# A change to a kernel

A Trainium2 kernel in raw Bass. Each change is traced through the code before it is run; then its result is given, and at the end why.

## The inputs

From the reference program:

~~~python
kernel_name = 'mk_conv_preact_d2_conv_nchw768_32eb48'
~~~

The reference program's inputs, by name, type and shape:

~~~text
x: float32 [2, 768, 64, 64]
L0_conv_in_proj_w: float32 [1536, 768]
L0_conv_conv_w: float32 [1536, 1, 3, 3]
L0_conv_conv_b: float32 [1536]
L0_conv_x_proj_w: float32 [56, 1536]
L0_conv_dt_w: float32 [1, 1536, 48]
L0_conv_dt_b: float32 [1, 1536]
L0_conv_A_log: float32 [1, 1536, 4]
L0_conv_D_param: float32 [1, 1536]
L0_conv_ln_g: float32 [1536]
L0_conv_ln_b: float32 [1536]
L0_conv_out_proj_w: float32 [768, 1536]
L1_conv_W_qkv: float32 [768, 768]
L1_conv_W_out: float32 [768, 768]
L1_conv_temp: float32 [12, 1]
~~~

## The kernel

This version passes the check below. Parts that the changes do not touch are left out, as marked.

~~~python
from contextlib import ExitStack
import concourse.bass as bass
from concourse import mybir
from concourse.alu_op_type import AluOpType as ALU
F32 = mybir.dt.float32
F32R = mybir.dt.float32r
ACT = mybir.ActivationFunctionType
AX = mybir.AxisListType
P = 128
EXPSET = "natural_log_exp_and_others"
SPSET = "softplus"
def wait(eng, sem, value):
    if value > 0:
        eng.wait_ge(sem, value)
def mean_var(vec, v, nc, s, sums, squares, n, own, tmp, shift_scale, shift_bias):
    m, q, r, d = (tmp[:, i:i + 1] for i in range(8, 12))
    nc.vector.reduce_sum(m, sums, AX.X).then_inc(s, 1)
    nc.vector.reduce_sum(q, squares, AX.X).then_inc(s, 1)
    nc.vector.reciprocal(r, shift_scale).then_inc(s, 1)
    vec.wait_ge(s, v + 3)
    nc.vector.tensor_scalar(own[:, 0:1], m, 1.0 / n, None, ALU.mult).then_inc(s, 1)
    nc.vector.tensor_scalar(q, q, r, 1.0 / n, ALU.mult, ALU.mult).then_inc(s, 1)
# ... lines 23 to 31 left out
MV = 10
# ... lines 33 to 61 left out
    def tensor_steps(v0, p0, a0):
        pe.wait_ge(v, v0 + 1)
        nc.tensor.matmul(psum[:, 0:1], quad, own[:, 0:1], start=True, stop=True).then_inc(p, 1)
        pe.wait_ge(v, v0 + 5)
        nc.tensor.matmul(psum[:, 1:2], quad, dev, start=True, stop=True).then_inc(p, 1)
    def scalar_steps(v0, p0, a0):
        act.wait_ge(v, v0 + 6)
        nc.scalar.activation(lg, var_g, ACT.Ln).then_inc(a, 1)
        act.wait_ge(a, a0 + 1)
        nc.scalar.activation(half, lg, ACT.Exp, scale=-0.5).then_inc(a, 1)
    return vector_steps, tensor_steps, scalar_steps
GN_V, GN_P, GN_A = 11, 2, 2
def build(nc, x, win, wout, xpw, dtw, cw, cols, alog, wqkv, wo2, temp, quad_d, pick_d, sel_d, selb_d,
          ident_d, out):
    B, C, H, W = x.shape
    T = H * W
    ROWS = 8
    N = ROWS * W
    CPB = H // ROWS
    NCH = B * CPB
    XT = C // P
    K = win.shape[0]
    NT = NCH * K
    R = dtw.shape[0]
    NS = 4
    PW = W + 2
    XTR = x.rearrange("b (p t) h w -> b p t (h w)", t=XT)
    OUTR = out.rearrange("b (p t) h w -> b p t (h w)", t=XT)
    x1_d = nc.dram_tensor("x1_scratch", [B, P, XT, T], F32).ap()
    woc_d = nc.dram_tensor("wout_scratch", [XT, P, K, P], F32).ap()
    bc_d = nc.dram_tensor("bc_scratch", [NCH, 2 * NS, N], F32).ap()
    ws_d = nc.dram_tensor("wsplit_scratch", [2, XT, P, 2, C], F32).ap()
    with ExitStack() as keep:
        def sbk(name, shape):
            return keep.enter_context(nc.sbuf_tensor(name, shape, F32))
# ... lines 97 to 103 left out
        shared = dict(B=B, C=C, T=T, N=N, ROWS=ROWS, W=W, CPB=CPB, NCH=NCH, XT=XT, K=K, NT=NT, R=R, NS=NS, PW=PW,
                      XTR=XTR, OUTR=OUTR, x1_d=x1_d, woc_d=woc_d, bc_d=bc_d, ws_d=ws_d, quad=quad, gsc=gsc, gbi=gbi,
# ... lines 106 to 110 left out
def layer0(nc, g):
    (B, C, T, N, ROWS, W, CPB, NCH, XT, K, NT, R, NS, PW) = (
        g[n] for n in "B C T N ROWS W CPB NCH XT K NT R NS PW".split())
    XTR, x1_d, woc_d, bc_d = g["XTR"], g["x1_d"], g["woc_d"], g["bc_d"]
    quad, gsc, gbi, stats1, gtmp = g["quad"], g["gsc"], g["gbi"], g["stats1"], g["gtmp"]
    sum1, sq1 = g["sum1"], g["sq1"]
    DI = K * P
    with ExitStack() as ctx:
        def sb(name, shape):
            return ctx.enter_context(nc.sbuf_tensor(name, shape, F32))
        cwt = sb("conv_w", [P, K, 9])
        colt = sb("cols", [P, 5, K])
        At = sb("A", [P, K * NS])
        xpt = sb("xproj_w", [P, K, 64])
        dtt = sb("dt_w", [64 + R, DI // 2])
# ... lines 126 to 130 left out
        with ExitStack() as c0:
            NXR = 4
            xs = c0.enter_context(nc.sbuf_tensor("xstage", [P, NXR, T], F32))
            stats0 = c0.enter_context(nc.sbuf_tensor("stats0", [P, CPB * XT, 6], F32))
            wst = c0.enter_context(nc.sbuf_tensor("wstage", [P, K, C], F32))
            wsg = c0.enter_context(nc.sbuf_tensor("wscaled", [P, K, C], F32))
            avg = c0.enter_context(nc.sbuf_tensor("avg", [P, P], F32))
            swap = c0.enter_context(nc.sbuf_tensor("swap", [P, P], F32))
            pm = c0.enter_context(nc.psum_tensor("pm", [P, 2, 512], F32))
            pb = c0.enter_context(nc.psum_tensor("pb", [P, 512], F32))
            pg = c0.enter_context(nc.psum_tensor("pg", [P, 512], F32))
            s_par = c0.enter_context(nc.semaphore("s_par"))
            s_wst = c0.enter_context(nc.semaphore("s_wst"))
            s_xs = [c0.enter_context(nc.semaphore(f"s_xs{n}")) for n in range(NXR)]
            s_st = c0.enter_context(nc.semaphore("s_st"))
            s_gv = c0.enter_context(nc.semaphore("s_gv"))
            s_gp = c0.enter_context(nc.semaphore("s_gp"))
            s_ga = c0.enter_context(nc.semaphore("s_ga"))
            s_set = c0.enter_context(nc.semaphore("s_set"))
            s_wsg = c0.enter_context(nc.semaphore("s_wsg"))
            s_cm = c0.enter_context(nc.semaphore("s_colmean"))
            s_bmp = c0.enter_context(nc.semaphore("s_bmp"))
            s_cen = c0.enter_context(nc.semaphore("s_cen"))
            s_wod = c0.enter_context(nc.semaphore("s_wod"))
            s_A = c0.enter_context(nc.semaphore("s_A"))
# ... lines 156 to 162 left out
            NB = T // 512
            with nc.Block() as block:
                @block.sync
                def _(sp):
                    for dst, src in params:
                        sp.dma_start(dst, src).then_inc(s_par, 16)
                    sp.wait_ge(s_set, 4)
                    sp.dma_start(xpt[:, :, 0:R + 2 * NS], g["xpw"]).then_inc(s_par, 16)
                    sp.dma_start(wst[:], g["wout"]).then_inc(s_wst, 16)
                    for t in range(XT):
# ... lines 173 to 182 left out
                def _(vec):
# ... lines 184 to 187 left out
                    for t in range(XT):
                        if t == XT - 2:
                            vec.wait_ge(s_cm, 2)
                            vec.wait_ge(s_wsg, K)
                            for k in range(K):
# ... lines 193 to 206 left out
                def _(act):
                    nc.scalar.preload_act_table_set(EXPSET)
                    act.wait_ge(s_par, 16 * (len(params) + 1))
                    nc.scalar.activation(At[:], At[:], ACT.Exp).then_inc(s_A, 1)
                    act.wait_ge(s_A, 1)
                    nc.scalar.mul(At[:], At[:], -1.0).then_inc(s_A, 1)
                    act.wait_ge(s_wst, 16)
                    for k in range(K):
                        nc.scalar.activation(wsg[:, k, :], wst[:, k, :], ACT.Copy,
                                             scale=lng[:, k:k + 1]).then_inc(s_wsg, 1)
                    norm_scalar(0, 0, 0)
                @block.tensor
                def _(pe):
                    pe.wait_ge(s_set, 1)
                    pe.wait_ge(s_wsg, K)
                    for h in range(2):
                        for k in range(K):
                            last = nc.tensor.matmul(pm[:, h, 0:H2], avg[:], wsg[:, k, h * H2:(h + 1) * H2],
                                                    start=(k == 0), stop=(k == K - 1))
                        last.then_inc(s_cm, 1)
                    for m in range(XT):
                        for k in range(K):
# ... lines 229 to 232 left out
        NW, NO, NV, NX, NG, ND = 2, 2, 3, 2, 3, 5
        NU = 3 * K + 4
        HALF = K // 2
        WV = sb("win_v", [P, NW * XT * P + NV * (ROWS + 2) * PW])
        WR = WV[:, 0:NW * XT * P].rearrange("p (s t q) -> p s t q", s=NW, t=XT)
        OR = sb("wout_ring", [P, NO, HALF, P])
        VS = WV[:, NW * XT * P:].rearrange("p (s r w) -> p s r w", s=NV, r=ROWS + 2)
        HA = sb("halo", [P, K, 2, W])
        UY = sb("uy", [P, NU, N])
        BB = sb("B_bc", [P, NS, N])
        CB = sb("C_bc", [P, NS, N])
        XN = sb("xn", [P, XT, N + W])
        XR = sb("x_res", [P, NX, N])
        G = sb("g_ring", [P, NG, NS, N])
        DL = sb("delta", [P, ND, N])
        DU = sb("du", [P, N])
        SQ = sb("sq", [P, 2, N])
        LS = sb("ln_sums", [P, N])
        CT = sb("conv_part", [P, 2, N])
        RS = sb("ln_rstd", [P, N])
        XD = sb("x_dbl", [P, N])
        JK = ctx.enter_context(nc.sbuf_tensor("sq_out", [P, N], mybir.dt.bfloat16))
        ST = sb("state", [P, K, NS])
        def ps(name, shape):
            return ctx.enter_context(nc.psum_tensor(name, shape, F32))
        p_in, p_cv, p_ln, p_op = (ps("p_" + n, [P, N]) for n in "in cv ln op".split())
        p_dt, p_da = ps("p_dt", [P, 2, N]), ps("p_da", [P, 2, N])
        p_sq, p_y = (p_ln[0:32, :], p_ln[32:64, :]), (p_ln[64:96, :], p_ln[96:P, :])
        def sem(name):
            return ctx.enter_context(nc.semaphore(name))
# ... lines 263 to 269 left out
        (s_xn, s_inp, s_row, s_rowev, s_vev, s_hin, s_hout, s_tap0, s_tap, s_silu, s_xp, s_xd, s_dt,
         s_delta, s_du, s_dbu, s_da, s_scan, s_scp, s_cm, s_skip,
         s_ns2, s_y, s_sq, s_ln, s_ls, s_mean, s_msq, s_e2, s_var, s_vare, s_lv, s_rs0, s_nt,
         s_rstd, s_op, s_ov, s_bn, s_pad, s_zero, s_oa, s_xe, s_xf, s_ct, s_conv) = (sem("q_" + n) for n in (
# ... lines 274 to 277 left out
        L_CONV, S_SP, L_CH, L_SCAN, L_Y, L_SQ = 2, 15, 16, 17, 18, 19
        NSP = 4
        S_XP, S_LN, S_OP = (13, 13, 14), 31, 31
        S_OV = S_OP + 2
        CL = NCH - 1
        S_PAIR = K * CL + L_SQ
        SLOTS = K * CL + S_LN + 3
        s_wol, s_opl, s_xll, s_xsl = sem("q_wol"), sem("q_opl"), sem("q_xll"), sem("q_xsl")
        WOA = XN[:].rearrange("p t n -> p (t n)")[:, 0:2 * K * P].rearrange("p (m k q) -> p m k q", m=2, k=K)
        WOB = WV[:, 0:2 * K * P].rearrange("p (m k q) -> p m k q", m=2, k=K)
        def tile(S, lag):
            i = S - lag
            return i if 0 <= i < NT else None
        def group_at(S):
            q, r = divmod(S - S_SP, NSP)
            return q if r == 0 and 0 <= q < NT // NSP else None
        def norms_before(S):
            return min(max((S - 2 - S_LN) // K + 1, 0), NCH)
        def deltas_by(S):
            return min(max(NSP * ((S - S_SP) // NSP + 1), 0), NT)
        def chunk_at(S, rel):
            c, r = divmod(S - rel, K)
            return c if r == 0 and 0 <= c < NCH else None
        def half_at(S):
            c, e = divmod(S - S_OP, K)
            return (c, *divmod(e, 2)) if 0 <= c < CL else (None, None, None)
        def out_at(S, rel):
            r, odd = divmod(S - rel, 2)
            return r if not odd and 0 <= r < XT * CL else None
# ... lines 307 to 309 left out
        NPIECE = CPB * XT
        S_NORM1 = NPIECE // 2 + 1
        def stage(n):
            return UY[:, NU - 4 + n % 4, :]
        def houts(i):
            if i < 0:
                return 0
            b, r = divmod(i, CPB * K)
            return b * (CPB - 1) * K + min(r + 1, (CPB - 1) * K)
        def hins(i):
            b, r = divmod(i, CPB * K)
            return b * (CPB - 1) * K + max(r - K + 1, 0)
        def zeros(i):
            b, r = divmod(i, CPB * K)
            return 2 * NV * b + min(r + 1, NV) + min(max(r + 1 - (CPB - 1) * K, 0), NV)
        def first_rows(i):
            b, r = divmod(i, CPB * K)
            return b * K + min(r + 1, K)
        def cols_of(c):
            k = c % CPB
            lo = 0 if k == 0 else (ROWS * k + 1) * W
            hi = T if k == CPB - 1 else (ROWS * (k + 1) + 1) * W
            return lo, hi
        def ucol(i):
            return UY[:, i % NU, :]
        TAPS = [(dy, dx) for dy in range(3) for dx in range(3) if (dy, dx) not in ((1, 1), (2, 1), (2, 2))]
        def last_bank(m):
            return (p_in[:], p_cv[:], p_dt[:, 0, :], p_dt[:, 1, :], p_op[:], p_ln[:])[m]
        def last_x(m):
            return UY[:, 32 + m, :]
        def norm_bank(c):
            return p_da[:] if c == CL else p_dt[:]
        def win_view(i, dy, dx):
            return VS[:, i % NV, dy:dy + ROWS, dx:dx + W]
        def rows(ap):
            return ap.rearrange("p (r w) -> p r w", w=W)
        def load_x(eng, c):
            lo, hi = cols_of(c)
            wait(eng, s_inp, K * c)
            eng.dma_start(XN[:, :, 0:hi - lo], XTR[c // CPB, :, :, lo:hi]).then_inc(s_xin, 16)
        with nc.Block() as block:
            @block.sync
            def _(sp):
                def load_win(i):
                    if i < NT:
                        wait(sp, s_inp, i - NW + 1)
                        sp.dma_start(WR[:, i % NW], g["win"][i % K]).then_inc(s_win[i % NW], 16)
                def load_wout(e):
                    if e < 2 * XT * CL + 4:
                        wait(sp, s_op, e - NO + 1)
                        m, h = divmod(e % (2 * XT), 2)
                        if e >= 2 * XT * CL:
                            m += XT - 2
                        sp.dma_start(OR[:, e % NO], woc_d[m, :, h * HALF:(h + 1) * HALF, :])\
                          .then_inc(s_wor[e % NO], 16)
# ... lines 365 to 367 left out
                for S in range(SLOTS):
# ... lines 369 to 397 left out
                    if c is not None:
                        sp.wait_ge(s_xd, c + 1)
                        sp.dma_start(bc_d[c], XD[R:R + 2 * NS, :]).then_inc(s_bw, 16)
                        sp.wait_ge(s_bw, 16 * (c + 1))
                        wait(sp, s_dbu, K * c)
                        sp.dma_start(BB[:].rearrange("p n t -> p (n t)"),
                                     bc_d[c, 0:NS].rearrange("n t -> (n t)").partition_broadcast(P))\
                          .then_inc(s_b, 16)
                    c = chunk_at(S, 16)
                    if c is not None:
                        for h in range(2):
                            wait(sp, s_cm, NS * K * c - 2 + 2 * h)
                            sp.dma_start(CB[:, 2 * h:2 * h + 2].rearrange("p n t -> p (n t)"),
                                         bc_d[c, NS + 2 * h:NS + 2 * h + 2].rearrange("n t -> (n t)")
                                         .partition_broadcast(P)).then_inc(s_c[h], 16)
                    if S == NT + 2:
# ... lines 414 to 432 left out
            def _(pe):
                def delta_pair(i, S):
                    pe.wait_ge(s_xd, i // K + 1)
                    wait(pe, s_delta, i)
                    wait(pe, s_var, norms_before(S))
                    wait(pe, s_rstd, norms_before(S))
                    for h in range(2):
                        jj = (i % K) // 2
                        nc.tensor.matmul(p_dt[:, h, :], dtt[64 * h:64 * h + R, jj * P:(jj + 1) * P],
                                         XD[64 * h:64 * h + R, :], start=True, stop=True).then_inc(s_dt, 1)
                def first_row(i):
                    pe.wait_ge(s_win[i % NW], 16 * (i // NW + 1))
                    pe.wait_ge(s_xn, i // K + 1)
                    wait(pe, s_vev, i)
                    wait(pe, s_hout, houts(i - 1))
                    for t in range(XT):
                        last = nc.tensor.matmul(p_in[:, 0:W], WR[:, i % NW, t, :], XN[:, t, 0:W],
                                                start=(t == 0), stop=(t == XT - 1))
                    last.then_inc(s_row, 1)
# ... lines 452 to 469 left out
                def fold_xproj(c):
                    pe.wait_ge(s_xe, c + 1)
                    nc.tensor.matmul(p_dt[:, 1, :], fold[:], XD[:], start=True, stop=True).then_inc(s_xf, 1)
                def out_proj(c, m, ks):
                    h = ks[0] // HALF
                    r = c * XT + m
                    e = 2 * r + h
                    if ks[0] == 0:
                        wait(pe, s_ov, r)
                    pe.wait_ge(s_wor[e % NO], 16 * (e // NO + 1))
                    for k in ks:
                        last = nc.tensor.matmul(p_op[:], OR[:, e % NO, k - h * HALF, :], ucol(c * K + k),
                                                start=(k == 0), stop=(k == K - 1))
                    if ks[-1] % HALF == HALF - 1:
                        last.then_inc(s_op, 1)
# ... lines 485 to 502 left out
                def last_out_proj(m):
                    for h in range(2):
                        e = 2 * XT * CL + 2 * (m - 4) + h
                        pe.wait_ge(s_wor[e % NO], 16 * (e // NO + 1))
                        for k in range(h * HALF, (h + 1) * HALF):
                            last = nc.tensor.matmul(last_bank(m), OR[:, e % NO, k - h * HALF, :], ucol(K * CL + k),
                                                    start=(k == 0), stop=(k == K - 1))
                        last.then_inc(s_op, 1)
                for S in range(SLOTS):
                    if S == S_NORM1:
                        norm1_tensor(0, 0, 0)
                    group = group_at(S)
                    new = tile(S, 0)
                    to_fold = chunk_at(S, S_XP[2] + 1)
                    within = new is not None and (new // K) % CPB > 0
# ... lines 518 to 521 left out
                    if group is not None:
                        delta_pair(NSP * group, S)
                    i = tile(S, L_SQ)
                    if i is not None and i % 2:
                        c, j = divmod(i, K)
# ... lines 527 to 547 left out
                    if c is not None:
                        pe.wait_ge(s_ls, c + 1)
                        pe.wait_ge(s_delta, deltas_by(S))
                        if c == CL:
                            pe.wait_ge(s_cm, NS * NT)
                        nc.tensor.matmul(norm_bank(c)[:, 0, :], pick[64:P, :], LS[64:P, :], start=True, stop=True)\
                          .then_inc(s_mean, 1)
# ... lines 555 to 575 left out
                pe.wait_ge(s_ov, XT * CL)
                last_out_proj(4)
                last_out_proj(5)
            @block.scalar
            def _(act):
                nc.scalar.preload_act_table_set(EXPSET)
                act.wait_ge(s_pad, 1)
                def load_norm(c):
                    lo, hi = cols_of(c)
                    act.wait_ge(s_xin, 16 * (c + 1))
                    b = c // CPB
                    o = XN[:, :, 0:hi - lo]
                    nc.scalar.activation(o, o, ACT.Identity, bias=gbi[:, b:b + 1], scale=gsc[:, b:b + 1])\
                      .then_inc(s_xn, 1)
                def decay(i, n):
                    j = i % K
                    act.wait_ge(s_delta, i + 1)
                    wait(act, s_cm, NS * i + n - 1)
                    nc.scalar.activation(p_da[:, n % 2, :], DL[:, i % ND, :], ACT.Exp,
                                         scale=At[:, j * NS + n:j * NS + n + 1]).then_inc(s_da, 1)
                def product(i, n):
                    wait(act, s_conv, 2 * (i - 1) + n + 1)
                    nc.scalar.activation(rows(CT[:, n]), win_view(i, 2, 1 + n), ACT.Copy,
                                         scale=cwt[:, i % K, 7 + n:8 + n]).then_inc(s_ct, 1)
                def row_out(i):
                    wait(act, s_tap, len(TAPS) * (i - NV + 1))
                    wait(act, s_ct, 2 * (i - NV + 1))
                    act.wait_ge(s_row, first_rows(i))
                    nc.scalar.activation(VS[:, i % NV, 1, 1:1 + W], p_in[:, 0:W], ACT.Copy).then_inc(s_rowev, 1)
                def softplus(i):
                    act.wait_ge(s_dt, i + 1)
                    if i >= ND:
                        act.wait_ge(s_du, i - ND + 1)
                        act.wait_ge(s_da, NS * (i - ND + 1))
                    nc.scalar.activation(DL[:, i % ND, :], p_dt[:, i % 2, :], ACT.Softplus,
                                         bias=dtb[:, i % K:i % K + 1]).then_inc(s_delta, 1)
                def evacuate(i):
                    c, j = divmod(i, K)
                    k = c % CPB
                    wait(act, s_tap, len(TAPS) * (i - NV + 1))
                    wait(act, s_ct, 2 * (i - NV + 1))
                    if k > 0:
                        act.wait_ge(s_hout, houts(i - K))
                        nc.scalar.activation(VS[:, i % NV, 0:2, 1:1 + W], HA[:, j], ACT.Copy)\
                          .then_inc(s_hin, 1)
                    act.wait_ge(s_inp, i + 1)
                    nr = ROWS - 1 if k == CPB - 1 else ROWS
                    nc.scalar.activation(VS[:, i % NV, 2:2 + nr, 1:1 + W], rows(p_in[:, 0:nr * W]), ACT.Copy)\
                      .then_inc(s_vev, 1)
                    if k < CPB - 1:
                        wait(act, s_hin, hins(i))
                        nc.scalar.activation(HA[:, j], rows(p_in[:, N - 2 * W:N]), ACT.Copy).then_inc(s_hout, 1)
                for S in range(SLOTS):
                    if S == S_NORM1:
                        norm1_scalar(0, 0, 0)
                    c = chunk_at(S, S_LN + 1)
                    if c is not None:
                        act.wait_ge(s_mean, c + 1)
                        act.wait_ge(s_e2, c + 1)
                        nc.scalar.activation(LS[:], norm_bank(c)[:, 0, :], ACT.Square).then_inc(s_msq, 1)
                    new = tile(S, 0)
                    if new is not None and S % K and (new // K) % CPB == 0:
                        row_out(new)
                    b = tile(S, L_CONV)
                    if b is not None:
                        j = b % K
# ... lines 642 to 646 left out
                        nc.scalar.activation(rows(p_cv[:]), win_view(b, 1, 1), ACT.Identity,
                                             bias=convb[:, j:j + 1], scale=cwt[:, j, 4:5]).then_inc(s_tap0, 1)
                    i = tile(S, L_SQ)
                    if i is not None:
                        act.wait_ge(s_y, i + 1)
                        wait(act, s_ln, 2 * (i // 2))
                        nc.scalar.activation(SQ[:, i % 2], ucol(i), ACT.Square).then_inc(s_sq, 1)
                    c = chunk_at(S, S_XP[2] + 1)
                    if c is not None:
                        act.wait_ge(s_xp, 2 * (c + 1))
                        wait(act, s_bw, 16 * c)
                        nc.scalar.activation(XD[:], p_dt[:, 0, :], ACT.Copy).then_inc(s_xe, 1)
                    if b is not None:
                        product(b, 0)
                    i = tile(S, L_SCAN)
                    if i is not None:
                        act.wait_ge(s_du, i + 1)
                        nc.scalar.activation(ucol(i), ucol(i), ACT.Copy, scale=Dp[:, i % K:i % K + 1])\
                          .then_inc(s_skip, 1)
                    if b is not None:
                        product(b, 1)
                    if i is not None:
                        decay(i, 2)
                        decay(i, 3)
                    c = chunk_at(S, S_XP[2] + 1)
                    if c is not None:
                        act.wait_ge(s_xf, c + 1)
                        nc.scalar.activation(XD[:], p_dt[:, 1, :], ACT.Copy).then_inc(s_xd, 1)
                    if S % K == 0 and S < NT:
                        load_norm(S // K)
                    c = chunk_at(S, S_LN + 1)
                    if c is not None:
                        act.wait_ge(s_vare, c + 1)
                        nb = norm_bank(c)[:, 0, :]
                        nc.scalar.activation(nb, LS[:], ACT.Ln).then_inc(s_lv, 1)
                        act.wait_ge(s_lv, c + 1)
                        nc.scalar.activation(nb, nb, ACT.Exp, scale=-0.5).then_inc(s_rs0, 1)
                    q = group_at(S)
                    if new is not None and S % K and q is None:
                        evacuate(new)
                    r = out_at(S, S_OV if S % 4 == 1 else S_OV + 1)
                    if S % 4 > 1:
                        r = None
# ... lines 690 to 697 left out
                    if S >= 6 and S % 4 == 2 and (S - 6) // 4 < NT // 4:
                        q = (S - 6) // 4
                        act.wait_ge(s_conv, 8 * (q + 1))
                        o = UY[:, 4 * q % NU:4 * q % NU + 4, :]
                        nc.scalar.activation(o, o, ACT.Silu).then_inc(s_silu, 1)
                        nc.scalar.preload_act_table_set(EXPSET)
                    q = group_at(S)
                    if q is not None:
                        nc.scalar.preload_act_table_set(SPSET)
                        softplus(NSP * q)
                        softplus(NSP * q + 1)
                        if new is not None:
                            evacuate(new)
                        softplus(NSP * q + 2)
                        softplus(NSP * q + 3)
                        nc.scalar.preload_act_table_set(EXPSET)
                    c = chunk_at(S, S_LN - 1)
                    if c is not None:
                        act.wait_ge(s_ln, K * (c + 1))
                        nc.scalar.activation(LS[:], p_ln[:], ACT.Copy).then_inc(s_ls, 1)
                    i = tile(S, L_CH)
                    if i is not None:
                        decay(i, 0)
                        decay(i, 1)
                    if new is not None and S % K == 0:
                        if (new // K) % CPB == 0:
                            row_out(new)
                        evacuate(new)
                for r in range(XT * CL, XT * NCH):
                    act.wait_ge(s_ov, r + 1)
                    wait(act, s_bn, r)
                    n = (r % XT) * CPB + CPB - 1
                    nc.scalar.activation(JK[:], last_x(r % XT), ACT.Square, bias=gbi[:, B - 1:B],
                                         scale=gsc[:, B - 1:B], accum_out=sq1[:, B - 1, n:n + 1]).then_inc(s_bn, 1)
            @block.gpsimd
            def _(pool):
                nc.gpsimd.memset(VS, 0.0).then_inc(s_pad, 1)
                pool.wait_ge(s_pad, 1)
                for S in range(SLOTS):
                    y, i = tile(S, L_Y), tile(S, L_CH)
                    if y is not None:
                        gi = G[:, y % NG]
                        pool.wait_ge(s_cm, NS * (y + 1))
                        nc.gpsimd.dma_start(gi[:, 0:2], gi[:, 2:4], accum_op=ALU.add).then_inc(s_ns1[y % NG], 16)
                    b = tile(S, L_CONV + 1)
                    if b is not None:
                        pool.wait_ge(s_ct, 2 * b + 1)
# ... lines 745 to 753 left out
                    if i is not None:
# ... lines 755 to 757 left out
                        pool.wait_ge(s_b, 16 * (c + 1))
                        nc.gpsimd.tensor_tensor(G[:, i % NG], DU[:].unsqueeze(1).broadcast_to([P, NS, N]),
                                                BB[:], ALU.mult).then_inc(s_dbu, 1)
                    if y is not None:
                        pool.wait_ge(s_ns1[y % NG], 16 * (y // NG + 1))
                        nc.gpsimd.tensor_tensor(gi[:, 0], gi[:, 0], gi[:, 1], ALU.add).then_inc(s_ns2, 1)
                    if y is not None:
                        pool.wait_ge(s_ns2, y + 1)
                        pool.wait_ge(s_skip, y + 1)
                        nc.gpsimd.tensor_tensor(ucol(y), ucol(y), gi[:, 0], ALU.add).then_inc(s_y, 1)
                    i = tile(S, 0)
                    if i is not None:
                        k, j = (i // K) % CPB, i % K
                        if j < NV and k in (0, CPB - 1):
                            wait(pool, s_tap, len(TAPS) * (i - NV + 1))
                            wait(pool, s_ct, 2 * (i - NV + 1))
                            nc.gpsimd.memset(VS[:, i % NV, 0 if k == 0 else ROWS + 1, :], 0.0).then_inc(s_zero, 1)
            @block.vector
            def _(vec):
                def scan(i, n):
                    c, j = divmod(i, K)
                    vec.wait_ge(s_dbu, i + 1)
                    vec.wait_ge(s_da, NS * i + n + 1)
                    init = 0.0
                    if c % CPB:
                        vec.wait_ge(s_scp, 2 * (i - K + 1))
                        init = ST[:, j, n:n + 1]
                    bank = p_da[:, n % 2, :]
                    nc.vector.tensor_tensor_scan(bank, bank, G[:, i % NG, n, :], init, ALU.mult, ALU.add)\
                      .then_inc(s_scan, 1)
                def keep_state(i, p):
                    vec.wait_ge(s_scan, NS * i + 2 * p + 2)
                    nc.vector.tensor_copy(ST[:, i % K, 2 * p:2 * p + 2], p_da[:, :, N - 1]).then_inc(s_scp, 1)
                def times_c(i, n):
                    vec.wait_ge(s_scan, NS * i + n + 1)
                    vec.wait_ge(s_c[n // 2], 16 * (i // K + 1))
                    nc.vector.tensor_tensor(G[:, i % NG, n], p_da[:, n % 2, :], CB[:, n], ALU.mult).then_inc(s_cm, 1)
                def tap(i, q):
                    dy, dx = TAPS[q]
                    c, j = divmod(i, K)
                    if q == 0:
                        vec.wait_ge(s_tap0, i + 1)
                    else:
                        vec.wait_ge(s_tap, len(TAPS) * i + q)
                    dst = p_cv[:]
                    if q == len(TAPS) - 1:
                        dst = ucol(i)
                        if i >= NU:
                            cf, jf = divmod(i - NU, K)
                            vec.wait_ge(s_op, 2 * XT * cf + 2 * XT - (1 if jf < HALF else 0))
                    nc.vector.scalar_tensor_tensor(rows(dst), win_view(i, dy, dx),
                                                   cwt[:, j, 3 * dy + dx:3 * dy + dx + 1],
                                                   rows(p_cv[:]), ALU.mult, ALU.add).then_inc(s_tap, 1)
                def scale_out(r):
                    vec.wait_ge(s_op, 2 * r + 2)
                    vec.wait_ge(s_rstd, r // XT + 1)
                    nc.vector.tensor_tensor(p_op[:], p_op[:], RS[:], ALU.mult).then_inc(s_oa, 1)
                def residual_add(r):
                    m = r % XT
                    vec.wait_ge(s_oa, r + 1)
                    vec.wait_ge(s_xrl[r % NX], 16 * (r // NX + 1))
                    bb, k = divmod(r // XT, CPB)
                    nc.vector.scalar_tensor_tensor(XR[:, r % NX, :], p_op[:], bm[:, m:m + 1], XR[:, r % NX, :],
                                                   ALU.add, ALU.add,
                                                   accum_out=sum1[:, bb, m * CPB + k:m * CPB + k + 1]).then_inc(s_ov, 1)
                for S in range(SLOTS):
                    for n in (2 * S - 2, 2 * S - 1):
                        if 0 <= n < NPIECE:
                            vec.wait_ge(s_xs[n % 4], 16 * (n // 4 + 1))
                            nc.vector.bn_stats(stats1[:, n, :], stage(n)).then_inc(s_st, 1)
                    if S == S_NORM1:
                        vec.wait_ge(s_st, NPIECE)
                        norm1_vector(0, 0, 0)
                    a, b, r = tile(S, L_SCAN), tile(S, L_CONV), out_at(S, S_OV)
                    if a is not None:
                        scan(a, 0)
                        scan(a, 1)
                        keep_state(a, 0)
                        times_c(a, 0)
                        times_c(a, 1)
                    c = chunk_at(S, S_LN + 1)
                    if c is not None:
                        vec.wait_ge(s_e2, c + 1)
                        vec.wait_ge(s_msq, c + 1)
                        nb = norm_bank(c)
                        nc.vector.tensor_tensor(nb[:, 1, :], nb[:, 1, :], LS[:], ALU.subtract).then_inc(s_var, 1)
                        vec.wait_ge(s_var, c + 1)
                        nc.vector.tensor_scalar(LS[:], nb[:, 1, :], 0.0, 1e-5, ALU.max, ALU.add).then_inc(s_vare, 1)
                    if r is not None:
                        scale_out(r)
                        residual_add(r)
                    if b is not None:
                        tap(b, 0)
                        tap(b, 1)
                        tap(b, 2)
                    if a is not None:
                        scan(a, 2)
                        scan(a, 3)
                        keep_state(a, 1)
                        times_c(a, 2)
                        times_c(a, 3)
                    if b is not None:
                        for n in range(3, len(TAPS)):
                            tap(b, n)
                    c = chunk_at(S, S_LN + 1)
                    if c is not None:
                        vec.wait_ge(s_rs0, c + 1)
                        nb = norm_bank(c)
                        nc.vector.tensor_tensor(RS[:], nb[:, 0, :], LS[:], ALU.mult).then_inc(s_nt, 1)
                        vec.wait_ge(s_nt, 3 * c + 1)
                        nc.vector.tensor_tensor(nb[:, 1, :], nb[:, 0, :], RS[:], ALU.mult).then_inc(s_nt, 1)
                        vec.wait_ge(s_nt, 3 * c + 2)
                        nc.vector.tensor_scalar(LS[:], nb[:, 1, :], -0.5, 1.5, ALU.mult, ALU.add).then_inc(s_nt, 1)
                        vec.wait_ge(s_nt, 3 * c + 3)
                        nc.vector.tensor_tensor(RS[:], nb[:, 0, :], LS[:], ALU.mult).then_inc(s_rstd, 1)
                def scale_last(r):
                    m = r % XT
                    if m < 4:
                        vec.wait_ge(s_opl, 2 * (m // 2) + m % 2 + 1)
                    else:
                        vec.wait_ge(s_op, 2 * XT * CL + 2 * (m - 4) + 2)
                    vec.wait_ge(s_rstd, NCH)
                    nc.vector.tensor_tensor(last_bank(m), last_bank(m), RS[:], ALU.mult).then_inc(s_oa, 1)
                def add_last(r):
                    m = r % XT
                    n = m * CPB + CPB - 1
                    vec.wait_ge(s_oa, r + 1)
                    vec.wait_ge(s_xll, 16 * XT)
                    nc.vector.scalar_tensor_tensor(last_x(m), last_bank(m), bm[:, m:m + 1], last_x(m), ALU.add, ALU.add,
                                                   accum_out=sum1[:, B - 1, n:n + 1]).then_inc(s_ov, 1)
# ... lines 888 to 890 left out
def layer1(nc, g):
    (B, C, T, N, CPB, XT) = (g[n] for n in "B C T N CPB XT".split())
# ... lines 893 to 895 left out
    NH = 12
    TB = N // P
    NR = 4
    with ExitStack() as ctx:
        def sb(name, shape, dtype=F32):
            return ctx.enter_context(nc.sbuf_tensor(name, shape, dtype))
        WX = sb("w_split", [P, XT, 2, C], F32R)
        WS = sb("wo_split", [P, 2, C], F32R)
        WR = sb("wo_raw", [P, C])
        XH = sb("x_split", [P, NR, 2, N], F32R)
        XC = sb("xc", [P, 2, XT, N])
        WW = sb("w_all", [P, XT, T])
        JK = sb("junk", [P, 2, N])
# ... lines 909 to 919 left out
        LT = sb("logits_t", [NH, N])
        PT = sb("pi_t", [NH, 2, 2, N], F32R)
        sh = sb("sh", [NH, CPB + 1])
        banks = ctx.enter_context(nc.psum_tensor("banks", [P, 8, N], F32))
# ... lines 924 to 927 left out
        def sem(name):
            return ctx.enter_context(nc.semaphore(name))
# ... lines 930 to 940 left out
        NP_ = 16 * len(params)
        NM, NF = 3, 6
        def steps(b):
            return group_norm_scale(nc.vector, nc.tensor, nc.scalar, nc, (s_gv, s_gp, s_ga),
                                    None, CPB * XT, gtmp, p_sm, quad[:], 1e-5,
                                    gsc[:, B + b:B + b + 1], gbi[:, B + b:B + b + 1])
        def wait_used(eng, h):
            if h >= 0:
                u, q = divmod(h, XT)
                if q == XT - 1:
                    eng.wait_ge(s_acc, XT * (u + 1))
                else:
                    eng.wait_ge(s_mm, (XT - 1) * u + q + 1)
        def hi(h):
            return XH[:, h % NR, 0, :]
        def lo(h):
            return XH[:, h % NR, 1, :]
        def f32(ap):
            return ap.bitcast(F32)
        with nc.Block() as block:
            @block.sync
            def _(sp):
                def store(b, k):
                    u = (2 * b + 1) * CPB + k
                    sp.wait_ge(s_ev, XT * (u + 1))
                    sp.dma_start(OUTR[b, :, :, k * N:(k + 1) * N], XC[:, k % 2]).then_inc(s_os[k % 2], 16)
                def load_weights(b, ph):
                    for q in range(XT):
                        wait_used(sp, XT * ((2 * b + ph) * CPB - 1) + q)
                        sp.dma_start(f32(WX[:, q]), ws_d[ph, q]).then_inc(s_wx[q], 16)
# ... lines 971 to 973 left out
                def load_x(b, k):
                    u = 2 * b * CPB + k
                    if k >= 2:
                        sp.wait_ge(s_lo, XT * (u - 1))
                    elif b:
                        sp.wait_ge(s_os[k], 16 * (b * CPB // 2))
                    sp.dma_start(XC[:, u % 2], x1_d[b, :, :, k * N:(k + 1) * N]).then_inc(s_xl[u % 2], 16)
# ... lines 981 to 1020 left out
                def product(b, ph, k):
                    u = (2 * b + ph) * CPB + k
                    for q in range(XT):
                        h = XT * u + q
                        if u == 0:
                            pe.wait_ge(s_wl, q + 1)
                        elif k == 0:
                            pe.wait_ge(s_wx[q], 16 * (2 * b + ph))
                        pe.wait_ge(s_lo, h + 1)
                        for m in range(XT):
                            if q == 0:
                                wait(pe, s_ev, XT * (u - 1) + m + 1)
                            cols = slice(m * P, (m + 1) * P)
                            nc.tensor.matmul(p_w[:, m, :], WX[:, q, 0, cols], hi(h), start=(q == 0), stop=False)
                            nc.tensor.matmul(p_w[:, m, :], WX[:, q, 0, cols], lo(h), start=False, stop=False)
                            last = nc.tensor.matmul(p_w[:, m, :], WX[:, q, 1, cols], hi(h),
                                                    start=False, stop=(q == XT - 1))
                            if q == XT - 1:
                                last.then_inc(s_acc, 1)
                        if q < XT - 1:
                            last.then_inc(s_mm, 1)
# ... lines 1042 to 1048 left out
                    def logits(k, tiles):
                        if k >= CPB:
                            return
                        cc = b * CPB + k
                        for t in tiles:
                            pe.wait_ge(s_w2, XT * cc + t + 1)
                            wait(pe, s_lt, cc)
                            last = nc.tensor.matmul(p_lt[0:NH, :], lsel[:, t, :], XC[:, k % 2, t, :],
                                                    start=(t == 0), stop=(t == XT - 1))
                            if t == XT - 1:
                                last.then_inc(s_lg, 1)
                    def broadcast(k, t):
                        if k < 0:
                            return
                        cc = b * CPB + k
                        n = XT * cc + t
                        pe.wait_ge(s_pl, cc + 1)
                        wait(pe, s_q, n - 1)
                        cols = slice(t * P, (t + 1) * P)
                        nc.tensor.matmul(p_pb[:, n % 2, :], selb[:, cols], PT[:, k % 2, 0, :], start=True, stop=False)
                        nc.tensor.matmul(p_pb[:, n % 2, :], selb[:, cols], PT[:, k % 2, 1, :], start=False, stop=True)\
                          .then_inc(s_pb, 1)
# ... lines 1071 to 1103 left out
            def _(act):
                nc.scalar.preload_act_table_set(EXPSET)
                act.wait_ge(s_wq, 16)
                for q in range(XT):
                    nc.scalar.activation(WX[:, q, 0, :], WW[:, q, 0:C], ACT.Copy).then_inc(s_wh, 1)
                act.wait_ge(s_par, NP_)
                nc.scalar.activation(selb[:], JK[0:NH].rearrange("p s n -> p (s n)")[:, 0:C], ACT.Copy)\
                  .then_inc(s_sel, 1)
                act.wait_ge(s_sel, 1)
                for b in range(B):
                    steps(b)[2](b * GN_V, b * GN_P, b * GN_A)
                for b in range(B):
                    act.wait_ge(s_gv, GN_V * B)
                    def squares(k, t):
                        n = XT * (b * CPB + k) + t
                        act.wait_ge(s_ev, XT * (2 * b * CPB + k) + t + 1)
                        wait(act, s_ss, n - 1)
                        nc.scalar.activation(JK[:, n % 2, :], WW[:, t, k * N:(k + 1) * N], ACT.Square,
                                             accum_out=n2[:, t, k:k + 1]).then_inc(s_ss, 1)
                    for k in range(CPB):
# ... lines 1124 to 1130 left out
                        def round_x(t):
                            wait_used(act, XT * u + t - NR)
                            nc.scalar.activation(hi(XT * u + t), XC[:, u % 2, t, :], ACT.Copy).then_inc(s_hi, 1)
                        for t in range(NR - 1):
                            round_x(t)
# ... lines 1136 to 1140 left out
                        if b == 0 and 1 <= k <= XT:
                            act.wait_ge(s_wor, 16 * k)
                            wait(act, s_wos, 16 * (k - 1))
                            nc.scalar.activation(WS[:, 0, :], WR[:], ACT.Copy).then_inc(s_oh, 1)
                    for t in range(XT):
                        squares(CPB - 1, t)
                    act.wait_ge(s_lo, XT * (2 * b + 1) * CPB)
                    def square_w(k, tiles):
                        if k >= CPB:
                            return
                        wait(act, s_lg, b * CPB + k - 1)
                        for t in tiles:
                            nc.scalar.activation(XC[:, k % 2, t, :], WW[:, t, k * N:(k + 1) * N], ACT.Square)\
                              .then_inc(s_w2, 1)
                    def keep_q(k, t):
                        if k >= 0:
                            n = XT * (b * CPB + k) + t
                            act.wait_ge(s_dn, n + 1)
                            nc.scalar.activation(WW[:, t, k * N:(k + 1) * N], JK[:, n % 2, :], ACT.Copy)\
                              .then_inc(s_qc, 1)
                    for k in range(-3, CPB):
# ... lines 1162 to 1172 left out
                        if softmax:
                            act.wait_ge(s_tp, cc + 2)
                            nc.scalar.activation(LT[:], p_pt[0:NH, :], ACT.Copy, accum_out=sh[:, k + 1:k + 2])\
                              .then_inc(s_sum, 1)
                            wait(act, s_pb, XT * cc)
                            nc.scalar.activation(PT[:, (k + 1) % 2, 0, :], p_pt[0:NH, :], ACT.Copy).then_inc(s_pt, 1)
                        square_w(k + 3, (4, 5))
                        if 0 <= k + 2 < CPB:
                            act.wait_ge(s_lg, cc + 3)
                            wait(act, s_pt, cc + 2)
                            nc.scalar.activation(LT[:], p_lt[0:NH, :], ACT.Copy).then_inc(s_lt, 1)
                        keep_q(k, 4)
                        keep_q(k, 5)
                    act.wait_ge(s_fin, NF * (b + 1))
                    act.wait_ge(s_qc, XT * CPB * (b + 1))
                    for k in range(CPB):
                        u = (2 * b + 1) * CPB + k
                        for t in range(XT):
                            wait_used(act, XT * u + t - NR)
                            nc.scalar.activation(hi(XT * u + t), WW[:, t, k * N:(k + 1) * N], ACT.Copy,
                                                 scale=small[:, 5, t:t + 1]).then_inc(s_hi, 1)
            @block.vector
# ... lines 1195 to 1206 left out
                    def keep_w(k, t):
                        n = XT * (2 * b * CPB + k) + t
                        vec.wait_ge(s_acc, n + 1)
                        if n == 0:
                            vec.wait_ge(s_wl, XT)
                        nc.vector.tensor_copy(WW[:, t, k * N:(k + 1) * N], p_w[:, t, :]).then_inc(s_ev, 1)
                    def rest_of_x(k, t):
                        h = XT * (2 * b * CPB + k) + t
                        vec.wait_ge(s_hi, h + 1)
                        nc.vector.tensor_sub(lo(h), XC[:, k % 2, t, :], f32(hi(h))).then_inc(s_lo, 1)
# ... lines 1217 to 1242 left out
                    def less_max(cc):
                        vec.wait_ge(s_tl, cc + 1)
                        nc.vector.tensor_reduce(mx[:, 0, :], lg, AX.X, ALU.max).then_inc(s_mx, 1)
                        vec.wait_ge(s_mx, NM * cc + 1)
                        wait(vec, s_pi, cc)
                        nc.vector.tensor_tensor(lz[:], lg, mx[:, 0, :].unsqueeze(2).broadcast_to([P, TB, NH]),
                                                ALU.subtract).then_inc(s_lz, 1)
                    def over_sum(cc):
                        vec.wait_ge(s_ez, cc + 1)
                        nc.vector.reduce_sum(mx[:, 1, :], lz[:], AX.X).then_inc(s_mx, 1)
                        vec.wait_ge(s_mx, NM * cc + 2)
                        nc.vector.reciprocal(mx[:, 2, :], mx[:, 1, :]).then_inc(s_mx, 1)
                        vec.wait_ge(s_mx, NM * cc + 3)
                        wait(vec, s_tp, cc)
                        nc.vector.tensor_tensor(pi[:], lz[:], mx[:, 2, :].unsqueeze(2).broadcast_to([P, TB, NH]),
                                                ALU.mult).then_inc(s_pi, 1)
                    def weigh(k, t):
                        if k < 0:
                            return
                        n = XT * (b * CPB + k) + t
                        o = WW[:, t, k * N:(k + 1) * N]
                        vec.wait_ge(s_pb, n + 1)
                        wait(vec, s_qc, n - 1)
                        nc.vector.tensor_tensor(JK[:, n % 2, :], o, p_pb[:, n % 2, :], ALU.mult).then_inc(s_q, 1)
                        vec.wait_ge(s_q, n + 1)
                        nc.vector.tensor_tensor_reduce(out=o, in0=o, in1=JK[:, n % 2, :], scale=1.0, scalar=0.0,
                                                       op0=ALU.mult, op1=ALU.add,
                                                       accum_out=dn[:, t, k:k + 1]).then_inc(s_dn, 1)
# ... lines 1271 to 1306 left out
                    def rest_of_q(k, t):
                        h = XT * ((2 * b + 1) * CPB + k) + t
                        vec.wait_ge(s_hi, h + 1)
                        nc.vector.scalar_tensor_tensor(lo(h), WW[:, t, k * N:(k + 1) * N], small[:, 5, t:t + 1],
                                                       f32(hi(h)), ALU.mult, ALU.subtract).then_inc(s_lo, 1)
                    def add_out(k, m):
                        u = (2 * b + 1) * CPB + k
                        vec.wait_ge(s_xl[u % 2], 16 * (u // 2 + 1))
                        vec.wait_ge(s_acc, XT * u + m + 1)
                        o = XC[:, u % 2, m, :]
                        nc.vector.tensor_tensor(o, o, p_w[:, m, :], ALU.add).then_inc(s_ev, 1)
# ... lines 1318 to 1327 left out
def kernel(**inputs):
# ... lines 1329 to 1332 left out
    C, DI = 768, 1536
    XT, K = C // P, DI // P
    NH = a["l1_temp"].shape[0]
    def col(v):
        return v.reshape(K, P).T
# ... lines 1338 to 1361 left out
    args = [nc.dram_tensor(n, v.shape, mybir.dt.from_np(v.dtype), kind="ExternalInput").ap()
            for n, v in arrays.items()]
    out = nc.dram_tensor("out", a["x"].shape, F32, kind="ExternalOutput").ap()
# ... lines 1365 to 1368 left out
~~~

## The check

Each version is built for the chip and then run in the instruction-level simulator with its race detector on. The run must end, and the outputs must be finite and agree with the reference within bounds. A version can fail by a data race, a semaphore race, a deadlock, NaN or inf, wrong values, a read of memory that it has not written, or a refusal by the build. The simulator fills memory that was never written with NaN and refuses most reads of bytes that still belong to an earlier tile.

## Change 1, to the kernel above

~~~diff
--- before.py
+++ after.py
@@ -593,6 +593,9 @@
                     wait(act, s_cm, NS * i + n - 1)
                     nc.scalar.activation(p_da[:, n % 2, :], DL[:, i % ND, :], ACT.Exp,
                                          scale=At[:, j * NS + n:j * NS + n + 1]).then_inc(s_da, 1)
+                def keep_state(i, p):
+                    act.wait_ge(s_scan, NS * i + 2 * p + 2)
+                    nc.scalar.activation(ST[:, i % K, 2 * p:2 * p + 2], p_da[:, :, N - 1], ACT.Copy).then_inc(s_scp, 1)
                 def product(i, n):
                     wait(act, s_conv, 2 * (i - 1) + n + 1)
                     nc.scalar.activation(rows(CT[:, n]), win_view(i, 2, 1 + n), ACT.Copy,
@@ -666,6 +669,8 @@
                     if b is not None:
                         product(b, 1)
                     if i is not None:
+                        keep_state(i, 0)
+                        act.wait_ge(s_scp, 2 * i + 1)
                         decay(i, 2)
                         decay(i, 3)
                     c = chunk_at(S, S_XP[2] + 1)
@@ -715,8 +720,12 @@
                     if c is not None:
                         act.wait_ge(s_ln, K * (c + 1))
                         nc.scalar.activation(LS[:], p_ln[:], ACT.Copy).then_inc(s_ls, 1)
+                    i = tile(S, L_SCAN)
+                    if i is not None:
+                        keep_state(i, 1)
                     i = tile(S, L_CH)
                     if i is not None:
+                        wait(act, s_scp, 2 * i)
                         decay(i, 0)
                         decay(i, 1)
                     if new is not None and S % K == 0:
@@ -785,9 +794,6 @@
                     bank = p_da[:, n % 2, :]
                     nc.vector.tensor_tensor_scan(bank, bank, G[:, i % NG, n, :], init, ALU.mult, ALU.add)\
                       .then_inc(s_scan, 1)
-                def keep_state(i, p):
-                    vec.wait_ge(s_scan, NS * i + 2 * p + 2)
-                    nc.vector.tensor_copy(ST[:, i % K, 2 * p:2 * p + 2], p_da[:, :, N - 1]).then_inc(s_scp, 1)
                 def times_c(i, n):
                     vec.wait_ge(s_scan, NS * i + n + 1)
                     vec.wait_ge(s_c[n // 2], 16 * (i // K + 1))
@@ -832,7 +838,6 @@
                     if a is not None:
                         scan(a, 0)
                         scan(a, 1)
-                        keep_state(a, 0)
                         times_c(a, 0)
                         times_c(a, 1)
                     c = chunk_at(S, S_LN + 1)
@@ -853,7 +858,6 @@
                     if a is not None:
                         scan(a, 2)
                         scan(a, 3)
-                        keep_state(a, 1)
                         times_c(a, 2)
                         times_c(a, 3)
                     if b is not None:
~~~

### Trace

1. Hunks in order.
   - Scalar gains `keep_state(i, p)`: waits s_scan, reads `p_da[:, :, N - 1]` in PSUM, writes `ST[:, i % K, 2*p:2*p+2]` in SBUF, increments s_scp.
   - Scalar, L_SCAN block: `keep_state(i, 0)` and a wait for s_scp 2i+1, before decays 2 and 3.
   - Scalar, slot end: `keep_state(i, 1)` for the L_SCAN tile, then `wait(act, s_scp, 2 * i)` before decays 0 and 1 of the L_CH tile.
   - Vector loses the definition and both calls.

2. Names and operands. `i` is the L_SCAN tile at the first insertion. At the second it is rebound to L_SCAN, then to L_CH, so decay still gets its own tile. K is 1536/128 = 12. The operand is [P, 2] fp32 from PSUM to [P, 2] fp32 in SBUF. ScalarE may read PSUM, and Copy is a filler function in every table set. Legal.

3. Could scalar hang on the first new wait? For i=0 it needs s_scan 2. Scans (0,0) and (0,1) need s_da 1 and 2, from decays issued at slot 16. For i=20 it needs s_scan 82. The following `decay(i, 2)` already waited for s_cm 4i+1, which vector issues after both scans. No new dependency on a later scalar instruction appears.

4. Could the slot-end wait hang? `keep_state(i, 1)` needs s_scan 4i+4. Scan (i,3) needs s_da 4i+4, from decay (i,3) earlier in the slot. At the same position, the old decay (i+1,0) waited for s_cm 4i+3, also issued after scan (i,3). In the last case, slot NT+16 with i=NT-1, no L_CH tile exists; vector then has no tap, and the norm branch needs (NT-16) divisible by 12, which is false. That closes the cycle question.

5. s_scp counts. Scalar raises it twice per tile: 2i+1, then 2i+2. With L_CH tile i+1, the wait is 2(i+1), exactly both. Vector's `vec.wait_ge(s_scp, 2 * (i - K + 1))` asks for 2 at i=12 when that chunk carries state, meaning both halves of tile 0. All printed increments have one producer, so no intermediate count is ambiguous.

6. Is ST overwritten before its reader finishes? Scans (i,0) and (i,1) read `ST[:, j, n:n+1]`, and the new write waits for s_scan 4i+2. The second pair waits for 4i+4. The next reader waits on s_scp. ST is ordered.

7. Does a decay overwrite the saved column? Decay (i,2) waits for s_scp 2i+1 and s_cm 4i+1; decay (i,3) then waits for s_cm 4i+2. Decay (i+1,0) waits for s_scp 2i+2. The last chunk's matmul into `p_da` waits for s_cm NS*NT and s_ls. The s_ls increment comes from scalar slot 12*CL+30 = NT+18, two slots after the final keep. ScalarE is strict FIFO, and it evacuates `p_ln` later in that queue. No overwrite is found.

8. What orders the new PSUM read against vector's remaining reads? The N-column tensor `[P, 2, N]` uses an index per bank, matching the 512-column banks elsewhere. After scan (0,1), s_scan is 2. Scalar may then read column N-1 of both indices. Vector, at the same point, runs `times_c(a, 0)`, reading all of `p_da[:, 0, :]`, then `times_c(a, 1)` on index 1. Its waits are s_scan 1 and 2, plus s_c. Neither engine waits for the other: scalar does not need s_cm for this read, and `times_c` does not wait for s_scp.

9. Does that matter for two reads? No bytes change, so values alone would not differ. The Trainium skill's PSUM page states that ScalarE and VectorE accessing one bank and quadrant together collide, reads against reads included, and colliding reads return mostly wrong data. Both operands cover all four quadrants. In the removed version, the keep and both products sat on one engine.

10. A middle trip repeats it: i=20 lets scalar read at s_scan 82 while vector reads for s_cm 81 and 82. At slot end s_scan 84 likewise opens the keep against times_c (20,2) and (20,3). The new scalar waits on s_scp protect later writes only.

11. Forecast: no deadlock, count error or stale state is seen. The standing fault is the unordered ScalarE and VectorE access to the `p_da` banks, first possible at tile 0, present for every tile. A detector that ignores read pairs would let it through; a bank-conflict check stops it. A data race is the likelier result.

Verdict before the run: it fails with a data race (chance of passing: 42 in 100).

### Result

The version failed with a data race.

~~~text
PsumBankConflict: PSUM bank conflict (core 0): Activation READ(p_da) and the earlier DVE READ(p_da) both use PSUM bank 6, partitions 0-31, and nothing orders them: the earlier instruction is DVE instruction #216 and engine Activation is only synchronized with DVE instructions through #215.
Prior Instruction I-20710 : DVE TensorTensor wait:S[s_c0]>=16 out=[dt.float32@g_ring_set:[[6144, 128], [1, 512]]] in=[dt.float32@p_da_set:[[1024, 128], [1, 512]], dt.float32@C_bc_set:[[2048, 128], [1, 512]]] op=AluOpType.mult  update:S[q_cm]++1
Current Instruction I-7525 : ACT Activation wait:S[q_scan]>=2 out=[dt.float32@state_set:[[48, 128], [1, 2]]] in=[dt.float32@p_da_set+511:[[1024, 128], [512, 2]], 0, 1, 0] func=ActivationFunctionType.Copy  update:S[q_scp]++1
~~~

## Trying a fix

Steps 8 and 9 found this fault: I-20710 is `times_c(0, 0)` and I-7525 is `keep_state(0, 0)`, released at q_scan 2, both in bank 6. The keep must wait for both products; s_cm NS * i + 2 * p + 2 supplies that for both halves.

~~~diff
--- before.py
+++ after.py
@@ -595,5 +595,5 @@
                                          scale=At[:, j * NS + n:j * NS + n + 1]).then_inc(s_da, 1)
                 def keep_state(i, p):
-                    act.wait_ge(s_scan, NS * i + 2 * p + 2)
+                    act.wait_ge(s_cm, NS * i + 2 * p + 2)
                     nc.scalar.activation(ST[:, i % K, 2 * p:2 * p + 2], p_da[:, :, N - 1], ACT.Copy).then_inc(s_scp, 1)
                 def product(i, n):
~~~

At count 4i+2p+2 both scans and both products of the pair are finished, so the keep reads p_da alone; the next scans need decays that follow it. The risk is a deadlock. Decays (i,3) and (i+1,1) already waited for these counts, and the last tile's products need nothing later on scalar. The matmul into p_da follows s_ls, issued after the last keep. A conflict hidden in left-out lines remains a small risk. Chance of passing: 92 in 100.

The patched version passed the check.

The run confirms that the checked orders hold and that the wait does not deadlock; the patched version was not run on a chip. The patch cures the fault and keeps both keeps on scalar. It gives up one overlap: decays (i,2) and (i+1,0), held by s_scp, can no longer run beside `times_c(i, 1)` and `times_c(i, 3)`. The try says that the keep must wait for the products, but the rule asks only for an order: products that wait for the keep through s_scp would also be apart from it. That order was not run, and whether it is free of deadlock was not traced.

## Why change 1 failed

The rule is that ScalarE and VectorE may not access one PSUM bank and quadrant together, two reads included. In the passing kernel the keep and the products were all on one engine, vector. By the measurements on the Trainium skill's PSUM page, colliding readers mostly get wrong data, so the values read could be wrong on a chip. No chip run is shown.

The trace in hindsight. Step 8 decided the case, and step 9 supplied the rule. Recounted, s_scan 82 and 84 for tile 20, s_scp 2 at tile 12, and NT+18 against NT+16 for the last keep all hold. The result settles the doubt left in step 11, whether the detector counts read pairs: it does, and at tile 0 as forecast. Step 8 leaned on each index being its own bank, with N not printed as a number; the message shows 512-column rows. The failing run stopped before the last slots, so it did not test steps 3 and 4 there; the patched version ran to the end with the later wait and met no deadlock.

To carry over. When a PSUM read moves between VectorE and ScalarE, check it against the reads left behind as well as the writes: two engines reading one bank and quadrant need an order between them, by a wait or a chain of waits, and a wait on the producer alone does not order the readers.
